# A change to a kernel

A Trainium2 kernel in raw Bass. Each change is traced through the code before it is run; then its result is given, and at the end why.

## The inputs

From the reference program:

~~~python
kernel_name = 'mk_adj_resnorm_d4_adj_r2_a3f381'
~~~

The reference program's inputs, by name, type and shape:

~~~text
x: float32 [16, 512, 128]
adj: float32 [512, 512]
L0_gnn_Wc: float32 [128, 128]
L0_gnn_bc: float32 [128]
L0_gnn_g1: float32 [128]
L0_gnn_be1: float32 [128]
L0_gnn_Wq: float32 [128, 128]
L0_gnn_Wk: float32 [128, 128]
L0_gnn_Wv: float32 [128, 128]
L0_gnn_Wo: float32 [128, 128]
L0_gnn_bo: float32 [128]
L0_gnn_g2: float32 [128]
L0_gnn_be2: float32 [128]
L0_gnn_W1: float32 [128, 256]
L0_gnn_b1: float32 [256]
L0_gnn_W2: float32 [256, 128]
L0_gnn_b2: float32 [128]
L0_gnn_g3: float32 [128]
L0_gnn_be3: float32 [128]
L1_gnn_Wg0: float32 [128, 128]
L1_gnn_bg0: float32 [128]
L1_gnn_Wg1: float32 [128, 128]
L1_gnn_bg1: float32 [128]
L1_gnn_Wih: float32 [4, 512, 128]
L1_gnn_Whh: float32 [4, 512, 128]
L1_gnn_bih: float32 [4, 512]
L1_gnn_bhh: float32 [4, 512]
L2_gnn_W1: float32 [256, 128]
L2_gnn_b1: float32 [256]
L2_gnn_g1: float32 [256]
L2_gnn_be1: float32 [256]
L2_gnn_W2: float32 [128, 256]
L2_gnn_b2: float32 [128]
L2_gnn_g2: float32 [128]
L2_gnn_be2: float32 [128]
L3_gnn_W: float32 [3, 128, 128]
L3_gnn_bias: float32 [128]
~~~

## The kernel

This version passes the check below. Parts that the changes do not touch are left out, as marked.

~~~python
from contextlib import ExitStack
import concourse.bass as bass
from concourse import mybir
ALU = mybir.AluOpType
ACT = mybir.ActivationFunctionType
AX = mybir.AxisListType
F32 = mybir.dt.float32
F32R = mybir.dt.float32r
P = 128
FULL = 4
FAST = 8
SQUARINGS = FULL + FAST + 1
MATVECS = 2
EPS = 1e-5
MASKED = 1.0e9
def nth(i, p, uses=1, use=0, base=0):
    return i * (2 * uses) + (2 * use + p + 1 + base)
def batch(b, d):
    return b[0], b[1] + d
def at(b, uses=1, use=0):
    i, off = b
    value = off * uses + use + 1
    return value if i is None else i * (2 * uses) + value
def program(nc, a, out):
    x_dram = a["x"]
    NB, N, D = x_dram.shape
    NT = N // P
    HEADS = 4
    HD = D // HEADS
    PAIRS = NB // 2
    SKIPS = a["L1_gnn_Wih"].shape[0]
    SLAB = 4
    SLABS = NB // SLAB
    LN_A = 3
# ... lines 35 to 41 left out
    NS = len(steps)
    NSL = sum(1 for s in steps if s[4] > 0)
# ... lines 44 to 51 left out
    NG = total
    with ExitStack() as ctx:
        def sb(name, shape, dtype=F32):
            return ctx.enter_context(nc.sbuf_tensor(name, shape, dtype))
        def sem(name):
            return ctx.enter_context(nc.semaphore(name))
        bank = [ctx.enter_context(nc.psum_tensor(f"bank{n}", [P, 512], F32)) for n in range(8)]
        X = sb("X", [P, NB * N])
        H = sb("H", [P, NB * N])
        adjT = sb("adjT", [P, NT, N])
        maskb = sb("maskb", [P, NT, N])
        Ahat = maskb
        ident = sb("ident", [P, P])
        ones = sb("ones", [P, P])
        halves = sb("halves", [P, 8])
        W = {n: sb(n, [P, D]) for n in ("Wc", "Wq", "Wk", "Wv", "Wo", "Wg0", "Wg1")}
# ... lines 68 to 99 left out
        vA = [sb(f"vA{p}", [P, NT, HEADS, HD + 1]) for p in range(2)]
        small = sb("small", [P, 64])
        NSLOT = 30
        arena = sb("arena", [P, NSLOT, 512])
        def slot(n, k=1):
            return arena[:, n:n + k, :]
        def tiles(n, w=D):
            return arena[:, n, 0:NT * w].rearrange("p (t d) -> p t d", t=NT)
        def spare(t, n, k):
            return t[:, n * 512:(n + k) * 512].rearrange("p (a b) -> p a b", b=512)
        adjR, Msym, Ba, Bb = (spare(X, 4 * n, 4) for n in range(4))
# ... lines 111 to 116 left out
        junk = H[:, 6656:7168]
        y0 = H[:, 7168:7172]
        WihT = slot(22, 4).rearrange("p a (b h) -> p (a b) h", h=P)
        WhhT = slot(26, 4).rearrange("p a (b h) -> p (a b) h", h=P)
        xT = [tiles(n) for n in range(2)]
        xpF, reluF = arena[:, 2, :], arena[:, 2, :]
        yT, ynT = tiles(3), tiles(4)
        x1F = arena[:, 5, :]
        prob = [arena[:, 6 + n, :] for n in range(2)]
        probT = [arena[:, 20 + n, :] for n in range(2)]
        oT = [tiles(8 + n) for n in range(2)]
        oF = arena[:, 10, :]
        zF, znT = arena[:, 11, :], tiles(12)
        x2F, hid, x3F, xaF = arena[:, 13, :], slot(14, 2), arena[:, 16, :], arena[:, 17, :]
        uT, h1F = tiles(18), arena[:, 19, :]
        tasks = [(t, h) for t in range(NT) for h in range(HEADS)]
        TASKS = len(tasks)
        BEFORE, AFTER, GRAPH = -18, TASKS + 3, 2 * TASKS + 11
        score_bank = [n % 3 for n in range(TASKS - 1)] + [1]
        OB, AB0, AB1, MB, GB = 3, 4, 5, 6, 7
        def bank_user(n):
            for d in range(1, TASKS):
                if score_bank[(n - d) % TASKS] == score_bank[n]:
                    return (n - d) % TASKS, int(n < d)
        def o_region(h):
            return slice(h * (HD + 1), (h + 1) * (HD + 1))
        G = [slot(6 * p, 4) for p in range(2)]
        cell, hst = ([arena[:, 6 * p + 4 + n, :] for p in range(2)] for n in range(2))
        diag = arena[:, NSLOT - 1, :]
        cF = [arena[:, 9 + p, :] for p in range(2)]
        cnT = [tiles(11 + p) for p in range(2)]
# ... lines 148 to 175 left out
        def of_batch(t, b):
            i, off = b
            if i is None:
                return t[:, off * N:(off + 1) * N]
            return t[:, bass.ds(i * (2 * N) + off * N, N)]
        def hold(eng, name, value):
            eng.wait_ge(s[name], value)
            eng.sem_inc(s["hold_sem"], 1)
        def halves_written(n):
            return 2 * n + 2 + (2 if n >= FULL else 0)
        def due(b, j, sigma):
            k, slot_of = divmod(sigma, TASKS)
            i, off = b
            n = off - k if i is None else 4 + off - k
            if slot_of != j or (i is None and not 0 <= n < NB):
                return None
            return batch(b, -k), n % 2, n
        def run_steps(eng, step):
            for b in range(-2, 4):
                step((None, b))
            with eng.Fori(2, PAIRS - 1) as i:
                for p in range(2):
                    step((i, p))
            for b in range(NB - 2, NB + 3):
                step((None, b))
        def run_pipe(eng, step, stages):
            peel = 4
            for b in range(peel):
                step((None, b), b % 2, [n <= b for n in range(stages)], b)
            with eng.Fori(peel // 2, PAIRS) as i:
                for p in range(2):
                    step((i, p), p, [True] * stages, peel)
            for b in range(NB, NB + stages - 1):
                step((None, b), b % 2, [b - n < NB for n in range(stages)], peel)
        HS = 2
        def windows(i, p, n):
            k, c, nb, w, t, last = steps[n]
            seq = H[:, bass.ds(i * (2 * SLAB * N) + (p * SLAB + c) * N, nb * N)].rearrange("p (b n) -> p b n", n=N)
            return seq[:, :, 0:w * k].rearrange("p b (w k) -> p b w k", k=k)[:, :, :, t]
        block = ctx.enter_context(nc.Block())
        @block.sync
        def _(sp):
            sp.dma_start(adjR, a["adj"].rearrange("(t p) m -> p t m", p=P)).then_inc(s["adj_loaded"], 16)
            for n in row_names:
                v = a[n]
                if len(v.shape) == 2:
                    v = v.rearrange("a b -> (a b)")
                k = v.shape[0] // P
                sp.dma_start(vecs[col[n]:col[n] + k, :], v.rearrange("(k p) -> k p", p=P)).then_inc(s["rows_loaded"], 16)
            for n, name in enumerate(token_bias):
                sp.dma_start(rows[0:1, n * D:(n + 1) * D], a[name].rearrange("(o d) -> o d", o=1)).then_inc(s["rows_loaded"], 16)
            for name, dst in W.items():
                layer = "L1_gnn_" if name.startswith("Wg") else "L0_gnn_"
                sp.dma_start(dst[:], a[layer + name]).then_inc(s["weights_loaded"], 16)
            sp.dma_start(W1[:], a["L0_gnn_W1"]).then_inc(s["weights_loaded"], 16)
            sp.dma_start(W2[:], a["L0_gnn_W2"].rearrange("(c p) d -> p c d", p=P)).then_inc(s["weights_loaded"], 16)
            sp.dma_start(W3[:], a["L3_gnn_W"].rearrange("k p d -> p k d")).then_inc(s["weights_loaded"], 16)
            sp.dma_start(WihR, a["L1_gnn_Wih"].rearrange("s (g p) h -> p (s g) h", p=P)).then_inc(s["weights_loaded"], 16)
            sp.dma_start(WhhR, a["L1_gnn_Whh"].rearrange("s (g p) h -> p (s g) h", p=P)).then_inc(s["weights_loaded"], 16)
            sp.dma_start(V1R, a["L2_gnn_W1"].rearrange("(c p) d -> p c d", p=P)).then_inc(s["weights_loaded"], 16)
            sp.dma_start(V2R, a["L2_gnn_W2"]).then_inc(s["weights_loaded"], 16)
            sp.wait_ge(s["lam_ready"], 1)
            def load_x(b, p):
                sp.dma_start(xT[p], (x_dram[b[1]:b[1] + 1, :, :] if b[0] is None else x_dram[bass.ds(b[0] * 2 + b[1], 1), :, :])
                             .rearrange("o (t q) d -> q (o t) d", q=P)).then_inc(s[f"x_loaded{p}"], 16)
            def stack(b, p):
                sp.wait_ge(s["split_done"], at(b))
                for part, (qpart, kpart) in enumerate(((q_high, k_high), (q_high, k_low), (q_low, k_high), (q_low, k_low))):
                    r = slice(part * HD, (part + 1) * HD)
                    for dst, src in ((Qs, qpart), (Ks, kpart)):
                        for h in range(HEADS):
                            sp.dma_start(dst[p][r, h, :].bitcast(F32), src[h * HD:(h + 1) * HD, :].bitcast(F32)) \
                                .then_inc(s[f"stacked{p}"], 16)
            for p in range(2):
                load_x((None, p), p)
            with sp.Fori(0, PAIRS - 1) as i:
                for p in range(2):
                    b = (i, p)
                    sp.wait_ge(s["agg_done"], at(b))
                    load_x(batch(b, 2), p)
                    stack(b, p)
            for p in range(2):
                stack((None, NB - 2 + p), p)
            with sp.Fori(0, PAIRS) as i:
                for p in range(2):
                    sp.wait_ge(s["n2_normed"], at((i, p + 1)))
                    sp.dma_start(out[bass.ds(i * 2 + p, 1), :, :].rearrange("o (t q) d -> q (o t) d", q=P), eoT[p]) \
                        .then_inc(s[f"out_stored{p}"], 16)
            for p in range(2):
                sp.wait_ge(s[f"out_stored{p}"], 16 + 16 * PAIRS)
        N_WEIGHTS = len(W) + 7
        N_ROWS = len(row_names) + len(token_bias)
        @block.tensor
        def _(pe):
            mm, tr = nc.tensor.matmul, nc.tensor.transpose
            def turn(dst, src):
                for t in range(NT):
                    ins = tr(dst[:, t * P:(t + 1) * P], src(t), ident[:])
                return ins
# ... lines 275 to 279 left out
            pe.wait_ge(s["rows_loaded"], 16 * N_ROWS)
            tr(bank[5][:, 0:ncol], vecs[0:ncol, :], ident[0:ncol, 0:ncol]).then_inc(s["cols_turned"], 1)
            pe.wait_ge(s["ones_ready"], 1)
            mm(bank[6][:, 0:3 * D], ones[0:1, :], rows[0:1, 0:3 * D], start=True, stop=True).then_inc(s["bias_spread"], 1)
            pe.wait_ge(s["weights_loaded"], 16 * N_WEIGHTS)
            pe.wait_ge(s["adjT_ready"], 1)
            for n in range(SKIPS):
                turn(bank[n], lambda t: WihR[:, n * 4 + t, :])
            turn(bank[4], lambda t: V1R[:, t, :] if t < 2 else V2R[:, (t - 2) * P:(t - 1) * P]).then_inc(s["weights_turned"], 1)
            pe.wait_ge(s["weights_ready"], 1)
            for n in range(SKIPS):
# ... lines 291 to 296 left out
            def square(i, n, src):
                pe.wait_ge(s["square_act"], i * 4 + halves_written(n))
                pe.wait_ge(s["square_dve"], i * 4 + halves_written(n))
                for m in range(NT):
                    for k in range(NT):
                        ins = mm(bank[m][:, :], src[:, k, m * P:(m + 1) * P], src[:, k, :], start=k == 0, stop=k == NT - 1)
                    ins.then_inc(s["squared"], 1)
                    if m == 0:
                        pe.wait_ge(s["trace_part"], i * 2 + (n + 2))
                        mm(bank[4][:, 0:1], ones[:], small[:, 4:5], start=True, stop=True).then_inc(s["trace_spread"], 1)
# ... lines 307 to 323 left out
            def step(b):
                for j in range(TASKS):
                    if d := due(b, j, j):
                        x, p, seen = d
                        t, h = tasks[j]
                        if j == 0:
                            q, off = x
                            v = 32 * 16 * (off // 2 + 1)
                            pe.wait_ge(s[f"stacked{p}"], v if q is None else q * (32 * 16) + v)
                        user, back = bank_user(j)
                        if back <= seen:
                            pe.wait_ge(s["probT_ready"], at(batch(x, -back), TASKS, user))
                        mm(bank[score_bank[j]][:, :], Qs[p][:, h, t * P:(t + 1) * P], Ks[p][:, h, :], start=True, stop=True) \
                            .then_inc(s["scores_done"], 1)
                    if d := due(b, j, BEFORE):
                        x, p, seen = d
                        q, off = x
                        pe.wait_ge(s[f"x_loaded{p}"], 16 * (off // 2 + 1) if q is None else q * 16 + 16 * (off // 2 + 1))
                        if seen >= 1:
                            pe.wait_ge(s["v_ready"], at(batch(x, -1)))
                            pe.wait_ge(s["split_done"], at(batch(x, -1)))
                        turn(bank[AB0], lambda t: xT[p][:, t, :]).then_inc(s["x_turned"], 1)
                        for t in range(NT):
                            ins = mm(bank[AB1][:, :], xT[p][:, t, :], adjT[:, t, :], start=t == 0, stop=t == NT - 1)
                        ins.then_inc(s["agg_done"], 1)
                    if d := due(b, j, BEFORE + 2):
                        pe.wait_ge(s["xp_ready"], at(d[0]))
                        for t in range(NT):
                            ins = mm(bank[AB0][:, t * D:(t + 1) * D], xpF[:, t * P:(t + 1) * P], W["Wc"][:], start=True, stop=True)
                        ins.then_inc(s["tok_done"], 1)
                    if d := due(b, j, BEFORE + 5):
                        pe.wait_ge(s["a_normed"], at(d[0]))
                        turn(bank[AB1], lambda t: ynT[:, t, :]).then_inc(s["a_turned"], 1)
                    if d := due(b, j, BEFORE + 7):
                        pe.wait_ge(s["x1_ready"], at(d[0]))
                        mm(bank[AB0][:, :], W["Wq"][:], x1F, start=True, stop=True).then_inc(s["q_done"], 1)
                        mm(bank[AB1][:, :], W["Wk"][:], x1F, start=True, stop=True).then_inc(s["k_done"], 1)
                    if d := due(b, j, BEFORE + 9):
                        pe.wait_ge(s["split_done"], at(d[0]))
                        for t in range(NT):
                            ins = mm(bank[AB0][:, t * D:(t + 1) * D], x1F[:, t * P:(t + 1) * P], W["Wv"][:], start=True, stop=True)
                        ins.then_inc(s["v_done"], 1)
                    if d := due(b, j, AFTER):
                        x, p, seen = d
                        pe.wait_ge(s["o_ready"], at(x, NT, NT - 1))
                        if seen >= 1:
                            pe.wait_ge(s["ln_out"], at(batch(x, -1), LN_A, 2))
                        turn(bank[MB], lambda t: oT[p][:, t, :]).then_inc(s["o_turned"], 1)
                    if d := due(b, j, AFTER + 1):
# ... lines 373 to 381 left out
                    if d := due(b, j, AFTER + 6):
                        x, p, seen = d
                        pe.wait_ge(s["ln_out"], at(x, LN_A, 0))
                        if seen >= 2:
                            pe.wait_ge(s["h_done"], at(batch(x, -2)))
                        mm(bank[MB][:, :], W1[:, 0:P], x2F, start=True, stop=True)
                        mm(bank[GB][:, :], W1[:, P:2 * P], x2F, start=True, stop=True).then_inc(s["mlp_done"], 1)
                    if d := due(b, j, AFTER + 8):
                        pe.wait_ge(s["g_ready"], at(d[0]))
                        for c in range(2):
                            ins = mm(bank[MB][:, :], W2[:, c, :], hid[:, c, :], start=c == 0, stop=c == 1)
                        ins.then_inc(s["w2_done"], 1)
                    for v, src, w in ((0, xaF, "Wg0"), (1, h1F, "Wg1")):
                        if d := due(b, j, GRAPH + 4 * v):
                            if v == 0:
                                pe.wait_ge(s["ln_out"], at(d[0], LN_A, 2))
                            else:
                                pe.wait_ge(s["h1_ready"], at(d[0]))
                            for t in range(NT):
                                ins = mm(bank[GB][:, t * D:(t + 1) * D], src[:, t * P:(t + 1) * P], W[w][:], start=True, stop=True)
                            ins.then_inc(s["gnn_tok"], 1)
                        if d := due(b, j, GRAPH + 4 * v + 2):
                            pe.wait_ge(s["u_ready"], at(d[0], 2, v))
                            for t in range(NT):
                                ins = mm(bank[GB][:, :], uT[:, t, :], adjT[:, t, :], start=t == 0, stop=t == NT - 1)
                            ins.then_inc(s["gnn_agg"], 1)
                    n = (j - 1) % TASKS
                    if d := due(b, j, n + 1):
                        pe.wait_ge(s["probs_ready"], at(d[0], TASKS, n))
                        turn(bank[score_bank[n]], lambda m: prob[n % 2][:, m * P:(m + 1) * P]).then_inc(s["probs_turned"], 1)
                    n = (j - 2) % TASKS
                    if d := due(b, j, n + 2):
                        x, p, seen = d
                        t, h = tasks[n]
                        pe.wait_ge(s["probT_ready"], at(x, TASKS, n))
                        if h == 0 and t > 0:
                            pe.wait_ge(s["o_ready"], at(x, NT, t - 1))
                        elif h == 0 and seen >= 1:
                            pe.wait_ge(s["o_ready"], at(batch(x, -1), NT, NT - 1))
                        for m in range(NT):
                            ins = mm(bank[OB][:, o_region(h)], probT[n % 2][:, m * P:(m + 1) * P], vA[p][:, m, h, :],
                                     start=m == 0, stop=m == NT - 1)
                        ins.then_inc(s["pv_done"], 1)
            run_steps(pe, step)
            pe.wait_ge(s["h_done"], NB)
            with pe.Fori(0, SLABS // 2) as i:
                for n, (k, c, nb, w, t, last) in enumerate(steps):
# ... lines 429 to 449 left out
            def step(b, p, on, first):
# ... lines 451 to 465 left out
                if on[2]:
                    pe.wait_ge(s["c_agF"], at(lb))
                    if first >= 4:
                        pe.wait_ge(s["c_bn_stats"], at(batch(b, -4)))
                    for c in range(2):
                        ins = mm(bank[4 + 2 * p + c][:, :], V1T[:, c, :], of_batch(H, lb), start=True, stop=True)
# ... lines 472 to 519 left out
        def _(act):
            go = nc.scalar.activation
            def c1(name, k=0):
                return cols[:, col[name] + k:col[name] + k + 1]
# ... lines 524 to 535 left out
            def square(i, n, dst):
                act.wait_ge(s["scale_ready"], i * 2 + (n + 1))
                for m in (0, 2):
                    act.wait_ge(s["squared"], i * 8 + (4 * n + m + 1))
                    go(dst[:, m, :], bank[m][:, :], ACT.Copy, scale=small[:, 8:9]).then_inc(s["square_act"], 1)
            with act.Fori(0, FULL // 2) as i:
                square(i, 0, Bb)
                square(i, 1, Ba)
            act.wait_ge(s["square_act"], 2 * FULL + 2)
            for m in (0, 2):
                go(Ra[:, m, :], Ba[:, m, :], ACT.Copy).then_inc(s["square_act"], 1)
# ... lines 547 to 550 left out
            def step(b):
                for j in range(TASKS):
                    if d := due(b, j, j):
                        x, p, seen = d
                        act.wait_ge(s["max_ready"], at(x, TASKS, j))
                        go(prob[j % 2], prob[j % 2], ACT.Exp, bias=negmax[p][:, j:j + 1], scale=-1.0).then_inc(s["probs_ready"], 1)
                    if d := due(b, j, BEFORE):
                        hold(act, "x_turned", at(d[0]))
                        go(of_batch(X, d[0]), bank[AB0][:, :], ACT.Copy).then_inc(s["xF_ready"], 1)
                    if d := due(b, j, BEFORE + 5):
                        act.wait_ge(s["a_turned"], at(d[0]))
                        go(reluF, bank[AB1][:, :], ACT.Relu, scale=c1("L0_gnn_g1"), bias=c1("L0_gnn_be1")).then_inc(s["relu_ready"], 1)
                    if d := due(b, j, BEFORE + 7):
                        act.wait_ge(s["q_done"], at(d[0]))
                        go(q_high[:], bank[AB0][:, :], ACT.Copy, scale=-float(HD) ** -0.5).then_inc(s["q_high_ready"], 1)
                        act.wait_ge(s["k_done"], at(d[0]))
                        go(k_high[:], bank[AB1][:, :], ACT.Copy).then_inc(s["k_high_ready"], 1)
                    if d := due(b, j, BEFORE + 9):
                        act.wait_ge(s["v_done"], at(d[0]))
# ... lines 570 to 574 left out
                    if d := due(b, j, AFTER + 5):
                        act.wait_ge(s["ln_turned"], at(d[0], LN_A, 0))
                        go(x2F, bank[MB][:, :], ACT.Identity, scale=c1("L0_gnn_g2"), bias=c1("L0_gnn_be2")).then_inc(s["ln_out"], 1)
                    if d := due(b, j, AFTER + 6):
                        act.wait_ge(s["mlp_done"], at(d[0]))
                        go(hid[:, 0, :], bank[MB][:, :], ACT.Gelu, bias=c1("L0_gnn_b1", 0))
                        go(hid[:, 1, :], bank[GB][:, :], ACT.Gelu, bias=c1("L0_gnn_b1", 1)).then_inc(s["g_ready"], 1)
                    if d := due(b, j, AFTER + 11):
                        act.wait_ge(s["ln_turned"], at(d[0], LN_A, 1))
                        go(x3F, bank[MB][:, :], ACT.Identity, scale=c1("L0_gnn_g3"), bias=c1("L0_gnn_be3")).then_inc(s["ln_out"], 1)
                    if d := due(b, j, AFTER + 15):
                        hold(act, "ln_turned", at(d[0], LN_A, 2))
                        go(of_batch(X, d[0]), bank[MB][:, :], ACT.Copy)
                        go(xaF, bank[MB][:, :], ACT.Copy).then_inc(s["ln_out"], 1)
                    if d := due(b, j, GRAPH + 2):
                        act.wait_ge(s["gnn_agg"], at(d[0], 2, 0))
                        go(h1F, bank[GB][:, :], ACT.Relu).then_inc(s["h1_ready"], 1)
                    if d := due(b, j, GRAPH + 6):
                        hold(act, "gnn_agg", at(d[0], 2, 1))
                        go(of_batch(H, d[0]), bank[GB][:, :], ACT.Relu).then_inc(s["h_done"], 1)
                    n = (j - 1) % TASKS
                    if d := due(b, j, n + 1):
                        act.wait_ge(s["probs_turned"], at(d[0], TASKS, n))
                        go(probT[n % 2], bank[score_bank[n]][:, :], ACT.Copy).then_inc(s["probT_ready"], 1)
            run_steps(act, step)
            with act.Fori(0, SLABS // 2) as i:
                for n, (k, c, nb, w, t, last) in enumerate(steps):
                    for p in range(2):
                        act.wait_ge(s["hs_ready"], nth(i, p, NS, n - 1, HS))
                        for g in gates[n]:
                            act.wait_ge(s[f"gates_done{p}"], i * NG + (number[n, g] + 1))
                            go(G[p][:, g, 0:nb * w], bank[4 * p + g][:, 0:nb * w], ACT.Tanh if g == 2 else ACT.Sigmoid,
                               bias=lbias[:, (k - 1) * 4 + g:(k - 1) * 4 + g + 1]).then_inc(s[f"acts_ready{p}"], 1)
                    for p in range(2):
                        act.wait_ge(s["c_ready"], nth(i, p, NS, n))
                        go(G[p][:, 2, 0:nb * w], cell[p][:, 0:nb * w], ACT.Tanh).then_inc(s["tc_ready"], 1)
            def step(b, p, on, first):
                nb = batch(b, -1)
                if on[1]:
                    hold(act, "c_turned", at(nb))
                    go(of_batch(X, nb), bank[2][:, :], ACT.Copy).then_inc(s["c_x2"], 1)
                    hold(act, "c_agg", at(nb))
                    go(of_batch(H, nb), bank[3][:, :], ACT.Copy).then_inc(s["c_agF"], 1)
# ... lines 618 to 630 left out
            def step(b, p, on, first):
# ... lines 632 to 635 left out
                if on[0]:
                    if first >= 2:
                        hold(act, "e_z", at(b2))
                    go(bnF[p], of_batch(H, b), ACT.Identity, scale=affine2[:, 0:1], bias=affine2[:, 1:2]).then_inc(s["e_bn"], 1)
                if on[2]:
                    act.wait_ge(s["e_lin"], at(b2))
# ... lines 642 to 646 left out
        def _(dve):
            v = nc.vector
            def trace(src, wait=None):
                for t in range(NT):
                    ins = v.tensor_tensor_reduce(out=junk[:, t * P:(t + 1) * P], in0=src[:, t, t * P:(t + 1) * P], in1=ident[:], scale=1.0,
                                                 scalar=0.0, op0=ALU.mult, op1=ALU.add, accum_out=small[:, t:t + 1])
                return ins
            def ccol(name, c=0):
                return cols[:, col[name] + c:col[name] + c + 1]
            links = [0]
            def link(ins):
                links[0] += 1
                ins.then_inc(s["prep_dve"], 1)
                dve.wait_ge(s["prep_dve"], links[0])
            def tile4(t3):
                return t3.rearrange("p a b -> p (a b)")
# ... lines 663 to 669 left out
            link(trace(Msym))
            v.tensor_reduce(small[:, 4:5], small[:, 0:4], AX.X, ALU.add).then_inc(s["trace_part"], 1)
            v.tensor_scalar(maskb[:, :, :].rearrange("p a b -> p (a b)"), tile4(adjR), 0.0, MASKED, ALU.is_le, ALU.mult).then_inc(s["mask_ready"], 1)
            dve.wait_ge(s["trace_spread"], 1)
            link(v.tensor_scalar(small[:, 5:6], bank[4][:, 0:1], 1.0 / N, None, ALU.mult))
# ... lines 675 to 680 left out
            def square(i, n, src, dst):
                dve.wait_ge(s["square_act"], i * 4 + halves_written(n))
                dve.wait_ge(s["square_dve"], i * 4 + halves_written(n))
                trace(src).then_inc(s["mat_ready"], 1)
                dve.wait_ge(s["mat_ready"], i * 2 + (n + 1))
                v.tensor_reduce(small[:, 4:5], small[:, 0:4], AX.X, ALU.add).then_inc(s["trace_part"], 1)
                dve.wait_ge(s["trace_spread"], i * 2 + (n + 2))
                v.reciprocal(small[:, 7:8], bank[4][:, 0:1]).then_inc(s["inv_trace"], 1)
                dve.wait_ge(s["inv_trace"], i * 2 + (n + 1))
                v.tensor_tensor(small[:, 8:9], small[:, 7:8], small[:, 7:8], ALU.mult).then_inc(s["scale_ready"], 1)
                dve.wait_ge(s["scale_ready"], i * 2 + (n + 1))
                for m in (1, 3):
                    dve.wait_ge(s["squared"], i * 8 + (4 * n + m + 1))
                    v.tensor_scalar(dst[:, m, :], bank[m][:, :], small[:, 8:9], None, ALU.mult).then_inc(s["square_dve"], 1)
            with dve.Fori(0, FULL // 2) as i:
                square(i, 0, Ba, Bb)
                square(i, 1, Bb, Ba)
            dve.wait_ge(s["square_dve"], 2 * FULL + 2)
            for m in (1, 3):
                v.tensor_copy(Ra[:, m, :], Ba[:, m, :]).then_inc(s["square_dve"], 1)
            with dve.Fori(0, FAST // 2) as i:
                square(i, FULL, Ra[:, :, :].bitcast(F32), Rb)
                square(i, FULL + 1, Rb[:, :, :].bitcast(F32), Ra)
            square(0, FULL + FAST, Ra[:, :, :].bitcast(F32), Ba)
            dve.wait_ge(s["square_act"], halves_written(SQUARINGS))
            dve.wait_ge(s["square_dve"], halves_written(SQUARINGS))
            v.tensor_reduce(y0, Ba, AX.X, ALU.add).then_inc(s["vec_ready"], 1)
            for n in range(MATVECS):
                dve.wait_ge(s["vec_done"], n + 1)
                v.tensor_copy(y0, bank[5][:, 0:4]).then_inc(s["vec_ready"], 1)
            dve.wait_ge(s["vec_ready"], MATVECS + 1)
            link(v.tensor_tensor(small[:, 24:28], y0, y0, ALU.mult))
            v.tensor_reduce(small[:, 17:18], small[:, 24:28], AX.X, ALU.add)
            dve.wait_ge(s["vec_done"], MATVECS + 1)
            link(v.tensor_tensor(small[:, 20:24], y0, bank[5][:, 0:4], ALU.mult))
            v.tensor_reduce(small[:, 16:17], small[:, 20:24], AX.X, ALU.add).then_inc(s["dots_ready"], 1)
            dve.wait_ge(s["dots_spread"], 1)
            link(v.tensor_copy(small[:, 28:30], bank[4][:, 0:2]))
            link(v.reciprocal(small[:, 30:31], small[:, 29:30]))
            link(v.tensor_tensor(small[:, 31:32], small[:, 28:29], small[:, 30:31], ALU.mult))
            link(v.tensor_scalar(small[:, 32:33], small[:, 31:32], 1e-8, None, ALU.add))
            link(v.reciprocal(small[:, 33:34], small[:, 32:33]))
            dve.wait_ge(s["cols_ready"], 1)
            v.tensor_tensor(lbias[:], cols[:, col["L1_gnn_bih"]:col["L1_gnn_bih"] + SKIPS * 4],
                            cols[:, col["L1_gnn_bhh"]:col["L1_gnn_bhh"] + SKIPS * 4], ALU.add)
            link(v.tensor_reduce(small[:, 36:40], adjR, AX.X, ALU.add))
            link(v.tensor_reduce(small[:, 40:44], adjT[:, :, :], AX.X, ALU.add))
            for t in range(NT):
                ins = v.tensor_tensor_reduce(out=junk[:, t * P:(t + 1) * P], in0=adjT[:, t, t * P:(t + 1) * P], in1=ident[:], scale=1.0,
                                             scalar=0.0, op0=ALU.mult, op1=ALU.add, accum_out=small[:, 44 + t:45 + t])
            link(ins)
            link(v.tensor_tensor(small[:, 48:52], small[:, 36:40], small[:, 40:44], ALU.add))
            link(v.scalar_tensor_tensor(out=small[:, 52:56], in0=small[:, 48:52], scalar=1.0, in1=small[:, 44:48], op0=ALU.add, op1=ALU.subtract))
            dve.wait_ge(s["vec_done"], MATVECS + 1)
            dve.wait_ge(s["weights_turned"], 2)
            dve.wait_ge(s["weights_ready"], 2)
            for p in range(2):
                v.memset(vA[p][:], 1.0)
            v.tensor_scalar(lam2[:], small[:, 33:34], 2.0, None, ALU.mult).then_inc(s["lam_ready"], 1)
            v.sem_inc(s["hs_ready"], HS)
            v.sem_inc(s["n2_normed"], 1)
            v.sem_inc(s["d_out"], 2)
            v.sem_inc(s["out_stored0"], 16)
            v.sem_inc(s["out_stored1"], 16)
            dve.wait_ge(s["lam_ready"], 1)
            dve.wait_ge(s["bias_ready"], 1)
            def norm(src, dst, q):
                for t in range(NT):
                    ins = v.tensor_scalar(dst[:, t, :], src[:, t, :], mv[q][:, t, 0:1], rstd[q][:, t:t + 1], ALU.subtract, ALU.mult)
                return ins
            def step(b):
                mbT = bank[MB][:, :].rearrange("p (t d) -> p t d", t=NT)
                for j in range(TASKS):
# ... lines 754 to 770 left out
                    if d := due(b, j, BEFORE + 1):
                        dve.wait_ge(s["agg_done"], at(d[0]))
                        dve.wait_ge(s["xF_ready"], at(d[0]))
                        v.scalar_tensor_tensor(out=xpF, in0=bank[AB1][:, :], scalar=lam2[:, 0:1], in1=of_batch(X, d[0]),
                                               op0=ALU.mult, op1=ALU.subtract).then_inc(s["xp_ready"], 1)
                    if d := due(b, j, BEFORE + 3):
                        dve.wait_ge(s["tok_done"], at(d[0]))
                        v.tensor_tensor(yT, bank[AB0][:, :].rearrange("p (t d) -> p t d", t=NT),
                                        biasB[:, 0:1, :].to_broadcast([P, NT, D]), ALU.add).then_inc(s["y_ready"], 1)
                        dve.wait_ge(s["y_ready"], at(d[0]))
                        for t in range(NT):
# ... lines 782 to 790 left out
                    if d := due(b, j, BEFORE + 8):
# ... lines 792 to 794 left out
                        dve.wait_ge(s["k_high_ready"], at(d[0]))
                        v.tensor_tensor(k_low[:], bank[AB1][:, :], k_high[:].bitcast(F32), ALU.subtract).then_inc(s["split_done"], 1)
                    if d := due(b, j, AFTER + 1):
                        dve.wait_ge(s["wo_done"], at(d[0]))
                        dve.wait_ge(s["x1_kept"], at(d[0]))
                        v.scalar_tensor_tensor(out=zF, in0=bank[MB][:, :], scalar=ccol("L0_gnn_bo"), in1=of_batch(H, d[0]),
                                               op0=ALU.add, op1=ALU.add).then_inc(s["z_ready"], 1)
                    if d := due(b, j, AFTER + 8):
                        dve.wait_ge(s["w2_done"], at(d[0]))
                        v.scalar_tensor_tensor(out=zF, in0=bank[MB][:, :], scalar=ccol("L0_gnn_b2"), in1=x2F,
                                               op0=ALU.add, op1=ALU.add).then_inc(s["z_ready"], 1)
                    for use, slot_s, slot_n in ((0, 3, 4), (1, 9, 10), (2, 13, 14)):
                        if d := due(b, j, AFTER + slot_s):
                            dve.wait_ge(s["z_turned"], at(d[0], LN_A, use))
                            for t in range(NT):
                                ins = v.bn_stats(st[1][:, t, :], mbT[:, t, :])
                            ins.then_inc(s["stats_ready"], 1)
                            hold(dve, "stats_ready", at(d[0], LN_A, use))
                            for t in range(NT):
                                ins = v.bn_aggr(mv[1][:, t, :], st[1][:, t, :])
                            ins.then_inc(s["aggr_ready"], 1)
                        if d := due(b, j, AFTER + slot_n):
                            dve.wait_ge(s["rstd_ready"], at(d[0], LN_A, use))
                            norm(mbT, znT, 1).then_inc(s["ln_normed"], 1)
                    for n in range(2):
                        if d := due(b, j, GRAPH + 4 * n + 1):
                            dve.wait_ge(s["gnn_tok"], at(d[0], 2, n))
                            v.tensor_tensor(uT, bank[GB][:, :].rearrange("p (t d) -> p t d", t=NT),
                                            biasB[:, 1 + n:2 + n, :].to_broadcast([P, NT, D]), ALU.add).then_inc(s["u_ready"], 1)
            run_steps(dve, step)
            with dve.Fori(0, SLABS // 2) as i:
                late = 0
                for n, (k, c, nb, w, t, last) in enumerate(steps):
                    cw = slice(0, nb * w)
                    for p in range(2):
                        if t == 0:
                            dve.wait_ge(s[f"acts_ready{p}"], i * NG + (number[n, 2] + 1))
                            v.tensor_tensor(cell[p][:, cw], G[p][:, 0, cw], G[p][:, 2, cw], ALU.mult).then_inc(s["c_ready"], 1)
                        else:
                            dve.wait_ge(s[f"acts_ready{p}"], i * NG + (number[n, 1] + 1))
                            v.tensor_tensor(G[p][:, 1, cw], G[p][:, 1, cw], cell[p][:, cw], ALU.mult)
                            dve.wait_ge(s[f"acts_ready{p}"], i * NG + (number[n, 2] + 1))
                            v.tensor_tensor(G[p][:, 0, cw], G[p][:, 0, cw], G[p][:, 2, cw], ALU.mult).then_inc(s["parts_ready"], 1)
                            dve.wait_ge(s["parts_ready"], nth(i, p, NSL, late))
                            v.tensor_tensor(cell[p][:, cw], G[p][:, 0, cw], G[p][:, 1, cw], ALU.add).then_inc(s["c_ready"], 1)
                    for p in range(2):
                        if last:
# ... lines 842 to 845 left out
                        else:
                            dve.wait_ge(s["tc_ready"], nth(i, p, NS, n))
                            dst, g3, tc = hst[p][:, cw], G[p][:, 3, cw], G[p][:, 2, cw]
                        v.tensor_tensor(dst, g3, tc, ALU.mult).then_inc(s["hs_ready"], 1)
                    late += t > 0
            dve.wait_ge(s["hs_ready"], HS + NS * SLABS)
# ... lines 852 to 866 left out
            def stats(src, q, done, aggregated, value):
                for t in range(NT):
                    ins = v.bn_stats(st[q][:, t, :], src[:, t, :])
                ins.then_inc(s[done], 1)
                hold(dve, done, value)
                for t in range(NT):
                    ins = v.bn_aggr(mv[q][:, t, :], st[q][:, t, :])
                ins.then_inc(s[aggregated], 1)
            def token_tiles(b):
                return b[:, :].rearrange("p (t d) -> p t d", t=NT)
# ... lines 877 to 892 left out
            def bn_finish(stats, bias, gain, shift, dst, rank):
                v.bn_aggr(small[:, 0:2], stats).then_inc(s["bn1_var"], 1)
                dve.wait_ge(s["bn1_rstd"], rank + 1)
                link(v.tensor_tensor(dst[:, 0:1], gain, small[:, 3:4], ALU.mult))
                if bias is not None:
                    link(v.tensor_tensor(small[:, 4:5], small[:, 0:1], bias, ALU.add))
                    link(v.tensor_tensor(small[:, 4:5], small[:, 4:5], bias, ALU.subtract))
                else:
                    link(v.tensor_copy(small[:, 4:5], small[:, 0:1]))
                link(v.tensor_tensor(small[:, 5:6], dst[:, 0:1], small[:, 4:5], ALU.mult))
                return v.tensor_tensor(dst[:, 1:2], shift, small[:, 5:6], ALU.subtract)
# ... lines 904 to 910 left out
            dve.wait_ge(s["d_stat"], NB)
            bn_finish(stats2[:, :], None, ccol("L2_gnn_g2"), ccol("L2_gnn_be2"), affine2[:, :], 2).then_inc(s["bn2_ready"], 1)
            def step(b, p, on, first):
                b1, b2, b3, b4 = (batch(b, -n) for n in (1, 2, 3, 4))
# ... lines 915 to 920 left out
                if on[4]:
                    q, off = b4
                    v_stored = 16 + 16 * (off // 2)
                    dve.wait_ge(s[f"out_stored{p}"], v_stored if q is None else q * 16 + v_stored)
                    dve.wait_ge(s["n2_rstd"], at(b4))
                    norm(token_tiles(bank[7]), eoT[p], 1).then_inc(s["n2_normed"], 1)
# ... lines 927 to 929 left out
                if on[3]:
                    dve.wait_ge(s["e_out"], at(b3))
                    v.scalar_tensor_tensor(out=e2F, in0=bank[6][:, :], scalar=ccol("L3_gnn_bias"), in1=e3F[1 - p],
                                           op0=ALU.add, op1=ALU.add).then_inc(s["e_z2"], 1)
                if on[2]:
                    dve.wait_ge(s["e_lin"], at(b2))
# ... lines 936 to 940 left out
        def _(pool):
            g = nc.gpsimd
            g.memset(ident[:], 0.0).then_inc(s["pool_step"], 1)
            g.memset(ones[:], 1.0).then_inc(s["ones_ready"], 1)
            g.memset(halves[:], -0.5).then_inc(s["pool_step"], 1)
# ... lines 946 to 949 left out
            def rsqrt(q, wait, value, mid, done):
                hold(pool, wait, value)
                g.tensor_scalar(vpe[q][:], mv[q][:, :, 1], EPS, None, ALU.add).then_inc(s[mid], 1)
                pool.wait_ge(s[mid], value)
                g.tensor_tensor(rstd[q][:], vpe[q][:], halves[:, 0:NT], ALU.pow).then_inc(s[done], 1)
            def step(b):
                for j in range(TASKS):
                    if d := due(b, j, BEFORE + 3):
                        rsqrt(0, "a_aggr", at(d[0]), "a_var", "a_rstd")
                    if d := due(b, j, BEFORE + 6):
                        hold(pool, "relu_ready", at(d[0]))
                        g.tensor_tensor(x1F, reluF, of_batch(X, d[0]), ALU.add).then_inc(s["x1_ready"], 1)
                        hold(pool, "x1_ready", at(d[0]))
                        g.tensor_copy(of_batch(H, d[0]), x1F).then_inc(s["x1_kept"], 1)
                    if d := due(b, j, AFTER + 12):
                        hold(pool, "ln_out", at(d[0], LN_A, 1))
                        g.tensor_tensor(zF, x3F, of_batch(X, d[0]), ALU.add).then_inc(s["z_ready"], 1)
                    for use, slot_s in ((0, 3), (1, 9), (2, 13)):
                        if d := due(b, j, AFTER + slot_s):
# ... lines 969 to 972 left out
            def step(b, p, on, first):
                if on[0]:
                    if first >= 2:
                        hold(pool, "c_z_turned", at(batch(b, -2)))
                    g.tensor_tensor(cF[p], of_batch(H, b), of_batch(X, b), ALU.add).then_inc(s["c_z"], 1)
                    rsqrt(p, "c_aggr", at(b), "c_var", "c_rstd")
            run_pipe(pool, step, 3)
            for n in range(3):
                pool.wait_ge(s["bn1_var"], n + 1)
                g.tensor_scalar(small[:, 2:3], small[:, 1:2], EPS, None, ALU.add).then_inc(s["pool_step"], 1)
                pool.wait_ge(s["pool_step"], n + 3)
                g.tensor_tensor(small[:, 3:4], small[:, 2:3], halves[:, 0:1], ALU.pow).then_inc(s["bn1_rstd"], 1)
# ... lines 985 to 993 left out
            def step(b, p, on, first):
                if on[0]:
                    if first >= 2:
                        hold(pool, "e_z_turned", at(batch(b, -2)))
                    hold(pool, "e_bn", at(b))
                    g.tensor_tensor(eF[p], bnF[p], of_batch(X, b), ALU.add).then_inc(s["e_z"], 1)
                if on[4]:
                    rsqrt(1, "n2_aggr", at(batch(b, -4)), "n2_var", "n2_rstd")
                if on[1]:
                    rsqrt(0, "n1_aggr", at(batch(b, -1)), "n1_var", "n1_rstd")
            run_pipe(pool, step, 5)
def kernel(**inputs):
# ... lines 1006 to 1010 left out
    for name, value in inputs.items():
        arrays[f"in_{name}"] = np.ascontiguousarray(value)
        args[name] = nc.dram_tensor(f"in_{name}", arrays[f"in_{name}"].shape, mybir.dt.from_np(arrays[f"in_{name}"].dtype),
                                    kind="ExternalInput").ap()
    out = nc.dram_tensor("out_0", arrays["in_x"].shape, F32, kind="ExternalOutput").ap()
# ... lines 1016 to 1019 left out
~~~

## The check

Each version is built for the chip and then run in the instruction-level simulator with its race detector on. The run must end, and the outputs must be finite and agree with the reference within bounds. A version can fail by a data race, a semaphore race, a deadlock, NaN or inf, wrong values, a read of memory that it has not written, or a refusal by the build. The simulator fills memory that was never written with NaN and refuses most reads of bytes that still belong to an earlier tile.

## Change 1, to the kernel above

~~~diff
--- before.py
+++ after.py
@@ -7,10 +7,10 @@
 F32 = mybir.dt.float32
 F32R = mybir.dt.float32r
 P = 128
-FULL = 4
-FAST = 8
+FULL = 2
+FAST = 10
 SQUARINGS = FULL + FAST + 1
-MATVECS = 2
+MATVECS = 1
 EPS = 1e-5
 MASKED = 1.0e9
 def nth(i, p, uses=1, use=0, base=0):
@@ -132,6 +132,8 @@
         tasks = [(t, h) for t in range(NT) for h in range(HEADS)]
         TASKS = len(tasks)
         BEFORE, AFTER, GRAPH = -18, TASKS + 3, 2 * TASKS + 11
+        X_AGG = (-6, -4, -2, -1)
+        G_AGG, SECOND = (2, 4, 5, 6), 7
         score_bank = [n % 3 for n in range(TASKS - 1)] + [1]
         OB, AB0, AB1, MB, GB = 3, 4, 5, 6, 7
         def bank_user(n):
@@ -251,7 +253,7 @@
             with sp.Fori(0, PAIRS - 1) as i:
                 for p in range(2):
                     b = (i, p)
-                    sp.wait_ge(s["agg_done"], at(b))
+                    sp.wait_ge(s["x_turned"], at(b))
                     load_x(batch(b, 2), p)
                     stack(b, p)
             for p in range(2):
@@ -335,17 +337,22 @@
                             pe.wait_ge(s["probT_ready"], at(batch(x, -back), TASKS, user))
                         mm(bank[score_bank[j]][:, :], Qs[p][:, h, t * P:(t + 1) * P], Ks[p][:, h, :], start=True, stop=True) \
                             .then_inc(s["scores_done"], 1)
+                    for t in range(NT):
+                        if d := due(b, j, BEFORE + X_AGG[t]):
+                            x, p, seen = d
+                            q, off = x
+                            if t == 0:
+                                pe.wait_ge(s[f"x_loaded{p}"], 16 * (off // 2 + 1) if q is None else q * 16 + 16 * (off // 2 + 1))
+                                if seen >= 1:
+                                    pe.wait_ge(s["split_done"], at(batch(x, -1)))
+                            ins = mm(bank[AB1][:, :], xT[p][:, t, :], adjT[:, t, :], start=t == 0, stop=t == NT - 1)
+                            if t == NT - 1:
+                                ins.then_inc(s["agg_done"], 1)
                     if d := due(b, j, BEFORE):
                         x, p, seen = d
-                        q, off = x
-                        pe.wait_ge(s[f"x_loaded{p}"], 16 * (off // 2 + 1) if q is None else q * 16 + 16 * (off // 2 + 1))
                         if seen >= 1:
                             pe.wait_ge(s["v_ready"], at(batch(x, -1)))
-                            pe.wait_ge(s["split_done"], at(batch(x, -1)))
                         turn(bank[AB0], lambda t: xT[p][:, t, :]).then_inc(s["x_turned"], 1)
-                        for t in range(NT):
-                            ins = mm(bank[AB1][:, :], xT[p][:, t, :], adjT[:, t, :], start=t == 0, stop=t == NT - 1)
-                        ins.then_inc(s["agg_done"], 1)
                     if d := due(b, j, BEFORE + 2):
                         pe.wait_ge(s["xp_ready"], at(d[0]))
                         for t in range(NT):
@@ -392,7 +399,7 @@
                             ins = mm(bank[MB][:, :], W2[:, c, :], hid[:, c, :], start=c == 0, stop=c == 1)
                         ins.then_inc(s["w2_done"], 1)
                     for v, src, w in ((0, xaF, "Wg0"), (1, h1F, "Wg1")):
-                        if d := due(b, j, GRAPH + 4 * v):
+                        if d := due(b, j, GRAPH + SECOND * v):
                             if v == 0:
                                 pe.wait_ge(s["ln_out"], at(d[0], LN_A, 2))
                             else:
@@ -400,11 +407,13 @@
                             for t in range(NT):
                                 ins = mm(bank[GB][:, t * D:(t + 1) * D], src[:, t * P:(t + 1) * P], W[w][:], start=True, stop=True)
                             ins.then_inc(s["gnn_tok"], 1)
-                        if d := due(b, j, GRAPH + 4 * v + 2):
-                            pe.wait_ge(s["u_ready"], at(d[0], 2, v))
-                            for t in range(NT):
+                        for t in range(NT):
+                            if d := due(b, j, GRAPH + SECOND * v + G_AGG[t]):
+                                if t == 0:
+                                    pe.wait_ge(s["u_ready"], at(d[0], 2, v))
                                 ins = mm(bank[GB][:, :], uT[:, t, :], adjT[:, t, :], start=t == 0, stop=t == NT - 1)
-                            ins.then_inc(s["gnn_agg"], 1)
+                                if t == NT - 1:
+                                    ins.then_inc(s["gnn_agg"], 1)
                     n = (j - 1) % TASKS
                     if d := due(b, j, n + 1):
                         pe.wait_ge(s["probs_ready"], at(d[0], TASKS, n))
@@ -586,10 +595,10 @@
                         hold(act, "ln_turned", at(d[0], LN_A, 2))
                         go(of_batch(X, d[0]), bank[MB][:, :], ACT.Copy)
                         go(xaF, bank[MB][:, :], ACT.Copy).then_inc(s["ln_out"], 1)
-                    if d := due(b, j, GRAPH + 2):
+                    if d := due(b, j, GRAPH + G_AGG[-1]):
                         act.wait_ge(s["gnn_agg"], at(d[0], 2, 0))
                         go(h1F, bank[GB][:, :], ACT.Relu).then_inc(s["h1_ready"], 1)
-                    if d := due(b, j, GRAPH + 6):
+                    if d := due(b, j, GRAPH + SECOND + G_AGG[-1]):
                         hold(act, "gnn_agg", at(d[0], 2, 1))
                         go(of_batch(H, d[0]), bank[GB][:, :], ACT.Relu).then_inc(s["h_done"], 1)
                     n = (j - 1) % TASKS
@@ -692,6 +701,16 @@
                 for m in (1, 3):
                     dve.wait_ge(s["squared"], i * 8 + (4 * n + m + 1))
                     v.tensor_scalar(dst[:, m, :], bank[m][:, :], small[:, 8:9], None, ALU.mult).then_inc(s["square_dve"], 1)
+            link(v.tensor_reduce(small[:, 36:40], adjR, AX.X, ALU.add))
+            link(v.tensor_reduce(small[:, 40:44], adjT[:, :, :], AX.X, ALU.add))
+            for t in range(NT):
+                ins = v.tensor_tensor_reduce(out=junk[:, t * P:(t + 1) * P], in0=adjT[:, t, t * P:(t + 1) * P], in1=ident[:], scale=1.0,
+                                             scalar=0.0, op0=ALU.mult, op1=ALU.add, accum_out=small[:, 44 + t:45 + t])
+            link(ins)
+            link(v.tensor_tensor(small[:, 48:52], small[:, 36:40], small[:, 40:44], ALU.add))
+            link(v.scalar_tensor_tensor(out=small[:, 52:56], in0=small[:, 48:52], scalar=1.0, in1=small[:, 44:48], op0=ALU.add, op1=ALU.subtract))
+            for p in range(2):
+                v.memset(vA[p][:], 1.0)
             with dve.Fori(0, FULL // 2) as i:
                 square(i, 0, Ba, Bb)
                 square(i, 1, Bb, Ba)
@@ -723,19 +742,9 @@
             dve.wait_ge(s["cols_ready"], 1)
             v.tensor_tensor(lbias[:], cols[:, col["L1_gnn_bih"]:col["L1_gnn_bih"] + SKIPS * 4],
                             cols[:, col["L1_gnn_bhh"]:col["L1_gnn_bhh"] + SKIPS * 4], ALU.add)
-            link(v.tensor_reduce(small[:, 36:40], adjR, AX.X, ALU.add))
-            link(v.tensor_reduce(small[:, 40:44], adjT[:, :, :], AX.X, ALU.add))
-            for t in range(NT):
-                ins = v.tensor_tensor_reduce(out=junk[:, t * P:(t + 1) * P], in0=adjT[:, t, t * P:(t + 1) * P], in1=ident[:], scale=1.0,
-                                             scalar=0.0, op0=ALU.mult, op1=ALU.add, accum_out=small[:, 44 + t:45 + t])
-            link(ins)
-            link(v.tensor_tensor(small[:, 48:52], small[:, 36:40], small[:, 40:44], ALU.add))
-            link(v.scalar_tensor_tensor(out=small[:, 52:56], in0=small[:, 48:52], scalar=1.0, in1=small[:, 44:48], op0=ALU.add, op1=ALU.subtract))
             dve.wait_ge(s["vec_done"], MATVECS + 1)
             dve.wait_ge(s["weights_turned"], 2)
             dve.wait_ge(s["weights_ready"], 2)
-            for p in range(2):
-                v.memset(vA[p][:], 1.0)
             v.tensor_scalar(lam2[:], small[:, 33:34], 2.0, None, ALU.mult).then_inc(s["lam_ready"], 1)
             v.sem_inc(s["hs_ready"], HS)
             v.sem_inc(s["n2_normed"], 1)
@@ -817,7 +826,7 @@
                             dve.wait_ge(s["rstd_ready"], at(d[0], LN_A, use))
                             norm(mbT, znT, 1).then_inc(s["ln_normed"], 1)
                     for n in range(2):
-                        if d := due(b, j, GRAPH + 4 * n + 1):
+                        if d := due(b, j, GRAPH + SECOND * n + 1):
                             dve.wait_ge(s["gnn_tok"], at(d[0], 2, n))
                             v.tensor_tensor(uT, bank[GB][:, :].rearrange("p (t d) -> p t d", t=NT),
                                             biasB[:, 1 + n:2 + n, :].to_broadcast([P, NT, D]), ALU.add).then_inc(s["u_ready"], 1)
~~~

### Trace

1. The hunks in order.
 - Constants: FULL 4→2, FAST 8→10, MATVECS 2→1.
 - New tuples X_AGG and G_AGG, and SECOND=7.
 - SP: the load into `xT[p]` waits on `x_turned` in place of `agg_done`.
 - PE: the X aggregation into AB1 (bank 5) is split over slots BEFORE-6, -4, -2, -1; the AB0 transpose stays at BEFORE, without the `split_done` wait.
 - PE: the second graph layer moves from +4 to +7; its aggregations into GB (bank 7) are split at +2, +4, +5, +6.
 - ACT: `h1F` at GRAPH+6, H at GRAPH+13.
 - DVE: the degree sums in `small[:, 36:56]`, `junk` and the `vA` memsets move before the squarings; u moves to GRAPH+7n+1.

2. Squaring counts. `halves_written(n)` gives 2n+2 below FULL and 2n+4 from FULL. With FULL=2 the full loop makes one trip: n=0 waits for 2, n=1 for 4. After it, `square_dve` stands at 2+2·2=6, which is `2 * FULL + 2`. The copies into Ra raise it to 8, and halves_written(2)=8. Five FAST trips cover n=2 to 11, with `i * 4` growing by the four halves of each trip. At the last trip, i=4, n=3 waits for 16+10=26, the same as halves_written(11). The tail n=12 needs 28, and 13 squarings need 30. SQUARINGS stays 13.

3. Buffers and trace counts. One full trip goes Ba→Bb→Ba, so `Ra` is copied from the right place; a fast trip goes Ra→Rb→Ra, so the tail reads Ra. `squared` uses i*8+4n+m+1, eight per trip, and `trace_part` uses i*2+n+2, two per trip. The printed counts agree. The fast loops of PE and ACT are left out.

4. MATVECS=1. The first `vec_ready` gives 1, the one copy after `vec_done`≥1 gives 2, and DVE waits for `MATVECS + 1`=2; `vec_done`≥2 then guards the product with bank 5. PE's side is partly left out. Could accuracy fall? The total squaring power is unchanged. Two more squarings use the F32R tiles, and the result goes through a Rayleigh quotient, where an error in the vector enters squared. Some numeric risk stays, but it is small.

5. Moved degree block. Its inputs are `adjR`, `adjT` and `ident`. `ident` was already read by `link(trace(Msym))`, and `adjR` by the maskb instruction. Is `adjT` written by then? Its writer and `adjT_ready` lie in left-out lines, as does the making of Msym just above; the printed lines do not show the order. The outputs, columns 36–56, touch none of the printed columns used by the squarings (0–8) or the dots (16–33). Every sum is closed by `link`, whose Python counter follows the new code order, so `prep_dve` values still match. `junk` is used by `trace` as well; `link(ins)` separates the two uses.

6. Moved memsets. `vA` is its own `sb` tensor. ACT's later writes to it come after work gated by `lam_ready`, and the lam2 instruction carrying that increment still follows the memsets on DVE. `vec_done`, `weights_turned` and `weights_ready` remain before lam2. `lbias` loses the linked sums behind it, but lam2 still follows it.

7. Slots of the X aggregation. TASKS=16. BEFORE=-18, so the sigmas are -24, -22, -20, -19, and divmod gives k=-2 with slots 8, 10, 12, 13; BEFORE itself is k=-2, slot 14. Trip b=-2 serves batch 0, and b=3 serves 5. In the loop, i=2, p=0 serves batch 6; the last i=PAIRS-2, p=1 serves NB-1. At b=NB-2, n=NB and `due` returns None. No quarter is lost or doubled, since all four share k.
 x_loaded for (2, off 2): 2·16+16·2=64, the fourth load in that parity, which is batch 6. Correct.

8. Is AB1 free at -24? Batch n-1 uses it last for K at BEFORE+7-16=-27, and DVE's `k_low` reads it at -26, after `k_high_ready`. That instruction increments `split_done`, and `if seen >= 1:` waits on `split_done` of n-1 before t=0. All earlier readers are covered. Between -24 and -19 the only other AB use is none: V of n-1 went to AB0 at -25. The open accumulation is therefore alone in bank 5, and starts elsewhere clear other banks only, by the zero region rule of the Trainium skill's PSUM page. Next, the xp instruction waits on `agg_done`, incremented at t==3.

9. AB0 at -18 lost `split_done`. V's matmul into AB0 had itself waited for `split_done` of that batch, and `v_ready` of n-1 follows V. The q readers are therefore ordered transitively.

10. `xT[p]` reuse. Does `x_turned` cover the aggregation reads? PE now issues the four aggregations before the transpose, and `turn` increments on its last instruction. The Trainium skill's TensorE page states that MATMULs start and complete in program order, and a transpose is a MATMUL. So `x_turned` of b means all reads of xT[p] ended. At(b) is 2i+p+1, matching one increment per batch from PE alone.

11. Could the earlier wait for x_loaded deadlock? The load of n needs `x_turned` of n-2 and, ahead of it on SP, stack(n-3) with `split_done` of n-3. PE has passed both points long before slot -24 of n. `split_done` of n-1 needs DVE at -26, which needs PE work at -27 and ACT at -27. No wait points forward.

12. Graph slots. GRAPH=43. First layer: tok 43, u 44, agg 45, 47, 48, 49, ReLU 49. Second: tok 50, u 51, agg 52, 54, 55, 56, ReLU 56. 56 is k=3, slot 8; the last step b=NB+2 gives batch NB-1, so it is reached.
 Who else uses GB? The MLP at AFTER+6=25 ≡ 9 mod 16, whereas the graph covers 11 through 8 cyclically. The MLP of n at 25 waits for `h_done` of n-2, which ACT makes at 56-32=24. This is one slot earlier, so it closes without a cycle. At 27, tok of n-1 is preceded on PE in that very slot by `g_ready` of n, so the Gelu reads of GB are finished.

13. Inside the graph. Agg t=0 waits on `u_ready`, so DVE has read GB and written uT. Tok v=1 waits on `h1_ready`, so ACT has read GB. uT is rewritten at 51 after `gnn_tok` of layer 1, which PE completes after the slot-49 aggregation. ACT's shifted `due` uses `G_AGG[-1]`=6, and DVE's uses `SECOND * n + 1`, in step with PE. `gnn_agg` still rises twice per batch, as at(…,2,v) assumes.

14. Names. The new `for t` loops rebind t after the score matmul has used it, and the PV block sets t again from tasks. `ins` is assigned before each then_inc. The operands are the same slices as before.

15. Weighing. Nothing printed breaks. The riskiest new access is the early read of `adjT`, whose writer is unseen, followed by the extra F32R squarings. The riskiest printed one, bank 5 opened six slots earlier, is closed by `pe.wait_ge(s["split_done"], at(batch(x, -1)))`. The forecast is a pass.

Verdict before the run: it passes the check (chance of passing: 82 in 100).

### Result

The version failed with a data race.

~~~text
PsumBankConflict: PSUM bank conflict (core 0): Activation READ(bank7) and the earlier PE WRITE(bank7) both use PSUM bank 7, partitions 0-31, and nothing orders them: the earlier instruction is PE instruction #3737 and engine Activation is only synchronized with PE instructions through #3733.
Prior Instruction I-2944 :  PE Matmult out=[dt.float32@bank7_set+384:[[512, 128], [1, 128]]] in=[dt.float32@Wg0_set:[[128, 128], [1, 128]], dt.float32@arena_set+9088:[[15360, 128], [1, 128]]] start_tensor_calc=True stop_tensor_calc=True tile_size=(128, 128) tile_position=(0, 0)  update:S[gnn_tok]++1
Current Instruction I-4998 : ACT Activation out=[dt.float32@H_set+7168:[[8192, 128], [1, 512]]] in=[dt.float32@bank7_set:[[512, 128], [1, 512]], 0, 1, 0] func=ActivationFunctionType.Relu  update:S[h_done]++1
~~~

## Trying a fix

ACT's ReLU into `H_set+7168` (7168 = 14·512, batch 14, `h_done`) reads bank 7. The earlier PE write is the t=3 matmul of `Wg0`: 9088 = 17·512+384 in the arena, thus `xaF`, for the next batch, 15. Counted from batch 14, `SECOND` moved the ReLU from slot 49 to 56. Batch 15's `ln_out` comes at 34+16=50, and its first-layer matmuls at 43+16=59. ACT order formerly put `h_done` before `ln_out`; now that wait proves nothing. Step 12's `h_done` wait sits in batch 16's MLP at slot 57, but NB=16, so `due` skips it. The first layer must itself wait for `h_done` of the previous batch. There the missing order is supplied for every batch, with `SECOND` kept; the other printed GB handovers have their own waits.

~~~diff
--- before.py
+++ after.py
@@ -403,4 +403,6 @@
                             if v == 0:
                                 pe.wait_ge(s["ln_out"], at(d[0], LN_A, 2))
+                                if d[2] >= 1:
+                                    pe.wait_ge(s["h_done"], at(batch(d[0], -1)))
                             else:
                                 pe.wait_ge(s["h1_ready"], at(d[0]))
~~~

`h_done` rises once per batch, so `at(batch(d[0], -1))` asks for 15 before batch 15's first-layer matmuls, exactly the ReLU of batch 14. That ReLU needs only `gnn_agg` from PE's slot 56, before the new wait at 59, so no cycle arises. Batch 0 is exempt. The next increment follows this batch's own aggregation, so no semaphore race appears. A second fault in left-out lines or a numeric miss remains possible, which keeps some doubt. Chance of passing: 89 in 100.

The patched version passed the check.

The run confirms that ordering batch 15's first-layer matmuls after `h_done` cures the race; the patched version was not run on a chip. For batches 1 to 14 the wait repeats one PE has already met in the next batch's MLP, so only the last batch gains an order. No part of the change is given up. "`SECOND` moved the ReLU from slot 49 to 56" is incomplete: `SECOND` adds 3 slots, `G_AGG[-1]` the other 4.

## Why change 1 failed

The rule is in the code: PE may rewrite `GB` only after ACT has read it. Before the change, ACT's program order protected the bank, since `ln_out` came after the previous batch's final ReLU. A chip would be harmed in two ways. Where the two overlap, the Trainium skill's PSUM page says that they raise an error and that colliding reads mostly get wrong data. Where the matmul comes first, it overwrites values that ACT has not yet read.

The trace in hindsight. Step 12 is where it went wrong. It closed bank 7 with "The MLP of n at 25 waits for `h_done` of n-2", and its arithmetic (24 against 25) is right, but that wait was tested only for the MLP's own writes. Step 13 then stayed "Inside the graph" of one batch. The final ReLU of one batch and the first-layer token matmul of the next were never paired.

Step 12 checked the last step only to see that the ReLU is reached, not whether the MLP that carries the wait still exists there.

Step 15 says "Nothing printed breaks", yet this order was missing from printed lines. Its named risks, the early `adjT` read and the extra fast squarings, are not what the message reports, and with them still in place the patched version passed.

To carry over. When a pipeline stage moves later, recheck every wait that covered its bank reads only because another increment followed on the same engine, pairing the last reader of batch n-1 with the first writer of batch n. Repeat this for the last batch, where a neighbouring batch's wait no longer exists.
